# Idle-time matmuls and expert-weight scheduling in the layer-1 wide attention and the expert phases

A Trainium2 kernel in raw Bass, reviewed for correctness before it was run.

## The reference

~~~python
import numpy as np
import jax
import jax.numpy as jnp
def _softmax(x, axis=-1):
    return jax.nn.softmax(x, axis=axis)
def _gelu(x):
    return jax.nn.gelu(x, approximate=True)
def _silu(x):
    return jax.nn.silu(x)
def _sigmoid(x):
    return jax.nn.sigmoid(x)
def _layernorm(x, axis=-1, eps=1e-05):
    m = jnp.mean(x, axis=axis, keepdims=True)
    v = jnp.var(x, axis=axis, keepdims=True)
    return (x - m) / jnp.sqrt(v + eps)
def _scatter_add(tgt, idx, src, axis=0):
    return tgt.at[idx].add(src)
def _segment_sum(src, seg, n):
    return jax.ops.segment_sum(src, seg, n)
kernel_name = 'mk_adaln_d2_jaxref_r8_bf8220'
def setup_inputs(seed: int=0):
    np.random.seed(seed)
    _w = jnp.asarray
    def _L0_attn_setup():
        import jax, jax.numpy as jnp
        import numpy as np
        HIDDEN = 256
        HEADS = 16
        HEAD_DIM = HIDDEN // HEADS
        SCALE = 1.0 / np.sqrt(HEAD_DIM).astype(np.float32)
        key = jax.random.key(seed)
        k1, k2, k3, k4, k5 = jax.random.split(key, 5)
        B, QL = (8, 128)
        NB, BS = (32, 128)
        query = jax.random.normal(k1, (B, QL, HIDDEN), dtype=jnp.float32)
        kv_k = jax.random.normal(k2, (NB, BS, HIDDEN), dtype=jnp.float32)
        kv_v = jax.random.normal(k3, (NB, BS, HIDDEN), dtype=jnp.float32)
        Wq = jax.random.normal(k4, (HIDDEN, HIDDEN), dtype=jnp.float32) * (1.0 / np.sqrt(HIDDEN))
        Wo = jax.random.normal(k5, (HIDDEN, HIDDEN), dtype=jnp.float32) * (1.0 / np.sqrt(HIDDEN))
        return {'query': query, 'kv_k': kv_k, 'kv_v': kv_v, 'Wq': Wq, 'Wo': Wo}
    _L0_attn_in = _L0_attn_setup()
    def _L0_ffn_setup():
        import jax, jax.numpy as jnp
        import numpy as np
        B, S, D, E, FF, TOPK = (4, 256, 256, 8, 64, 2)
        key = jax.random.key(seed)
        k0, k1, k2, k3, k4 = jax.random.split(key, 5)
        x = jax.random.normal(k0, (B, S, D), dtype=jnp.float32)
        router_w = jax.random.normal(k1, (E, D), dtype=jnp.float32) * 0.02
        w1 = jax.random.normal(k2, (E, D, FF), dtype=jnp.float32) * 0.02
        w2 = jax.random.normal(k3, (E, FF, D), dtype=jnp.float32) * 0.02
        w3 = jax.random.normal(k4, (E, D, FF), dtype=jnp.float32) * 0.02
        return {'x': x, 'router_w': router_w, 'w1': w1, 'w2': w2, 'w3': w3}
    _L0_ffn_in = _L0_ffn_setup()
    _L0_c = _w((lambda *s: np.random.randn(*s).astype(np.float32) * 0.05)(1, 256))
    _L0_wmod = _w((lambda *s: np.random.randn(*s).astype(np.float32) * 0.05)(256, 6 * 256) * 256 ** (-0.5))
    def _L1_attn_setup():
        import jax, jax.numpy as jnp
        import numpy as np
        B, SQ, H = (2, 256, 256)
        NH = 16
        HN = H // NH
        key = jax.random.key(seed)
        ks = jax.random.split(key, 6)
        query = jax.random.normal(ks[0], (B, SQ, H), dtype=jnp.float32)
        k_in = jax.random.normal(ks[1], (B, SQ, H), dtype=jnp.float32)
        v_in = jax.random.normal(ks[2], (B, SQ, H), dtype=jnp.float32)
        Wqkv = jax.random.normal(ks[3], (3 * H, H), dtype=jnp.float32) * (1.0 / np.sqrt(H))
        Wproj = jax.random.normal(ks[4], (H, H), dtype=jnp.float32) * (1.0 / np.sqrt(H))
        bproj = jnp.zeros((H,), dtype=jnp.float32)
        return {'query': query, 'key': k_in, 'value': v_in, 'Wqkv': Wqkv, 'Wproj': Wproj, 'bproj': bproj}
    _L1_attn_in = _L1_attn_setup()
    def _L1_ffn_setup():
        import jax, jax.numpy as jnp
        import numpy as np
        B, S, D = (2, 256, 256)
        H, HD = (16, 128)
        E, K, I = (16, 6, 176)
        SI = 352
        EPS = 1e-06
        def rmsnorm(x, w):
            v = jnp.mean(jnp.square(x), axis=-1, keepdims=True)
            return x * jax.lax.rsqrt(v + EPS) * w
        key = jax.random.key(seed)
        ks = jax.random.split(key, 14)
        s = 0.02
        return {'hidden_states': jax.random.normal(ks[0], (B, S, D), jnp.float32), 'ln1_w': jnp.ones((D,), jnp.float32), 'ln2_w': jnp.ones((D,), jnp.float32), 'wq': jax.random.normal(ks[1], (D, H * HD), jnp.float32) * s, 'wk': jax.random.normal(ks[2], (D, H * HD), jnp.float32) * s, 'wv': jax.random.normal(ks[3], (D, H * HD), jnp.float32) * s, 'wo': jax.random.normal(ks[4], (H * HD, D), jnp.float32) * s, 'gate_w': jax.random.normal(ks[5], (E, D), jnp.float32) * s, 'eg_w': jax.random.normal(ks[6], (E, I, D), jnp.float32) * s, 'eu_w': jax.random.normal(ks[7], (E, I, D), jnp.float32) * s, 'ed_w': jax.random.normal(ks[8], (E, D, I), jnp.float32) * s, 'sg_w': jax.random.normal(ks[9], (SI, D), jnp.float32) * s, 'su_w': jax.random.normal(ks[10], (SI, D), jnp.float32) * s, 'sd_w': jax.random.normal(ks[11], (D, SI), jnp.float32) * s}
    _L1_ffn_in = _L1_ffn_setup()
    _L1_c = _w((lambda *s: np.random.randn(*s).astype(np.float32) * 0.05)(1, 256))
    _L1_wmod = _w((lambda *s: np.random.randn(*s).astype(np.float32) * 0.05)(256, 6 * 256) * 256 ** (-0.5))
    _d = {'L0_attn_query': _L0_attn_in['query'], 'L0_attn_kv_k': _L0_attn_in['kv_k'], 'L0_attn_kv_v': _L0_attn_in['kv_v'], 'L0_attn_Wq': _L0_attn_in['Wq'], 'L0_attn_Wo': _L0_attn_in['Wo'], 'L0_ffn_router_w': _L0_ffn_in['router_w'], 'L0_ffn_w1': _L0_ffn_in['w1'], 'L0_ffn_w2': _L0_ffn_in['w2'], 'L0_ffn_w3': _L0_ffn_in['w3'], 'L0_c': _L0_c, 'L0_wmod': _L0_wmod, 'L1_attn_key': _L1_attn_in['key'], 'L1_attn_value': _L1_attn_in['value'], 'L1_attn_Wqkv': _L1_attn_in['Wqkv'], 'L1_attn_Wproj': _L1_attn_in['Wproj'], 'L1_attn_bproj': _L1_attn_in['bproj'], 'L1_ffn_ln1_w': _L1_ffn_in['ln1_w'], 'L1_ffn_ln2_w': _L1_ffn_in['ln2_w'], 'L1_ffn_wq': _L1_ffn_in['wq'], 'L1_ffn_wk': _L1_ffn_in['wk'], 'L1_ffn_wv': _L1_ffn_in['wv'], 'L1_ffn_wo': _L1_ffn_in['wo'], 'L1_ffn_gate_w': _L1_ffn_in['gate_w'], 'L1_ffn_eg_w': _L1_ffn_in['eg_w'], 'L1_ffn_eu_w': _L1_ffn_in['eu_w'], 'L1_ffn_ed_w': _L1_ffn_in['ed_w'], 'L1_ffn_sg_w': _L1_ffn_in['sg_w'], 'L1_ffn_su_w': _L1_ffn_in['su_w'], 'L1_ffn_sd_w': _L1_ffn_in['sd_w'], 'L1_c': _L1_c, 'L1_wmod': _L1_wmod}
    _x0 = _d['L0_attn_query']
    _d['L0_attn_query'] = jax.random.normal(jax.random.fold_in(jax.random.key(seed), 1), (1, 1024, 256), dtype=_x0.dtype)
    del _x0
    return _d
def reference(L0_attn_query, L0_attn_kv_k, L0_attn_kv_v, L0_attn_Wq, L0_attn_Wo, L0_ffn_router_w, L0_ffn_w1, L0_ffn_w2, L0_ffn_w3, L0_c, L0_wmod, L1_attn_key, L1_attn_value, L1_attn_Wqkv, L1_attn_Wproj, L1_attn_bproj, L1_ffn_ln1_w, L1_ffn_ln2_w, L1_ffn_wq, L1_ffn_wk, L1_ffn_wv, L1_ffn_wo, L1_ffn_gate_w, L1_ffn_eg_w, L1_ffn_eu_w, L1_ffn_ed_w, L1_ffn_sg_w, L1_ffn_su_w, L1_ffn_sd_w, L1_c, L1_wmod):
    def _L0_attn_ref(query, kv_k, kv_v, Wq, Wo):
        import jax, jax.numpy as jnp
        import numpy as np
        HIDDEN = 256
        HEADS = 16
        HEAD_DIM = HIDDEN // HEADS
        SCALE = 1.0 / np.sqrt(HEAD_DIM).astype(np.float32)
        B, QL, _ = query.shape
        NB, BS, _ = kv_k.shape
        KV = NB * BS
        Q = (query @ Wq.T).reshape(B, QL, HEADS, HEAD_DIM)
        K = kv_k.reshape(KV, HEADS, HEAD_DIM)
        V = kv_v.reshape(KV, HEADS, HEAD_DIM)
        scores = jnp.einsum('bqhd,khd->bhqk', Q, K) * SCALE
        attn = jax.nn.softmax(scores, axis=-1)
        out = jnp.einsum('bhqk,khd->bqhd', attn, V).reshape(B, QL, HIDDEN)
        return out @ Wo.T
    def _L0_ffn_ref(x, router_w, w1, w2, w3):
        import jax, jax.numpy as jnp
        import numpy as np
        B, S, D, E, FF, TOPK = (4, 256, 256, 8, 64, 2)
        bsz, seq, dim = x.shape
        num_experts = router_w.shape[0]
        x_flat = x.reshape(-1, dim)
        expert_scores = x_flat @ router_w.T
        top_scores, selected = jax.lax.top_k(expert_scores, TOPK)
        top_scores = jax.nn.softmax(top_scores.astype(jnp.float32), axis=-1).astype(x.dtype)
        flat_expert_idx = selected.reshape(-1)
        num_tokens_per_expert = jnp.bincount(flat_expert_idx, length=num_experts)
        sorted_indices = jnp.argsort(flat_expert_idx, stable=True)
        scatter_indices = sorted_indices // TOPK
        x_gathered = x_flat[scatter_indices]
        scores_sorted = top_scores.reshape(-1)[sorted_indices]
        xb = x_gathered.astype(jnp.bfloat16)
        gs = num_tokens_per_expert.astype(jnp.int32)
        w1b = w1.astype(jnp.bfloat16)
        w2b = w2.astype(jnp.bfloat16)
        w3b = w3.astype(jnp.bfloat16)
        x1 = jax.lax.ragged_dot(xb, w1b, gs)
        x3 = jax.lax.ragged_dot(xb, w3b, gs)
        h = jax.nn.silu(x1) * x3
        routed = jax.lax.ragged_dot(h, w2b, gs).astype(x.dtype)
        weighted = routed * scores_sorted[:, None]
        out_flat = jnp.zeros_like(x_flat).at[scatter_indices].add(weighted)
        return out_flat.reshape(bsz, seq, dim)
    def _L1_attn_ref(query, key, value, Wqkv, Wproj, bproj):
        import jax, jax.numpy as jnp
        import numpy as np
        B, SQ, H = (2, 256, 256)
        NH = 16
        HN = H // NH
        b, sq, h = query.shape
        nh, hn = (NH, HN)
        norm = 1.0 / jnp.sqrt(jnp.asarray(hn, query.dtype))
        x = jnp.transpose(query, (1, 0, 2)).reshape(sq * b, h)
        mixed = x @ Wqkv.T
        mixed = mixed.reshape(sq, b, nh, 3, hn)
        q = mixed[..., 0, :]
        k = mixed[..., 1, :]
        v = mixed[..., 2, :]
        q = q.reshape(sq, b * nh, hn).transpose(1, 0, 2)
        k = k.reshape(sq, b * nh, hn).transpose(1, 0, 2)
        v = v.reshape(sq, b * nh, hn).transpose(1, 0, 2)
        attn = jnp.einsum('gqd,gkd->gqk', q, k) * norm
        attn = jax.nn.softmax(attn, axis=-1)
        ctx = jnp.einsum('gqk,gkd->gqd', attn, v)
        ctx = ctx.reshape(nh, b, sq, hn)
        ctx = jnp.transpose(ctx, (2, 1, 0, 3)).reshape(sq * b, h)
        out = ctx @ Wproj.T + bproj
        out = out.reshape(sq, b, h)
        return jnp.transpose(out, (1, 0, 2))
    def _L1_ffn_ref(hidden_states, ln1_w, ln2_w, wq, wk, wv, wo, gate_w, eg_w, eu_w, ed_w, sg_w, su_w, sd_w):
        import jax, jax.numpy as jnp
        import numpy as np
        B, S, D = (2, 256, 256)
        H, HD = (16, 128)
        E, K, I = (16, 6, 176)
        SI = 352
        EPS = 1e-06
        def rmsnorm(x, w):
            v = jnp.mean(jnp.square(x), axis=-1, keepdims=True)
            return x * jax.lax.rsqrt(v + EPS) * w
        b, s, d = hidden_states.shape
        x = hidden_states
        h = rmsnorm(x, ln1_w)
        q = (h @ wq).reshape(b, s, H, HD)
        k = (h @ wk).reshape(b, s, H, HD)
        v = (h @ wv).reshape(b, s, H, HD)
        scores = jnp.einsum('bqhd,bkhd->bhqk', q, k) / np.sqrt(HD).astype(np.float32)
        causal = jnp.tril(jnp.ones((s, s), bool))
        scores = jnp.where(causal, scores, jnp.float32(-1000000000.0))
        attn = jax.nn.softmax(scores, axis=-1)
        ao = jnp.einsum('bhqk,bkhd->bqhd', attn, v).reshape(b, s, H * HD) @ wo
        x = x + ao
        h = rmsnorm(x, ln2_w)
        t = h.reshape(-1, d)
        T = t.shape[0]
        logits = t @ gate_w.T
        probs = jax.nn.softmax(logits, axis=-1)
        topv, topi = jax.lax.top_k(probs, K)
        topv = topv / jnp.sum(topv, axis=-1, keepdims=True)
        cw = jnp.zeros((T, E), t.dtype).at[jnp.arange(T)[:, None], topi].add(topv)
        g = jnp.einsum('td,eid->eti', t, eg_w)
        u = jnp.einsum('td,eid->eti', t, eu_w)
        hh = jax.nn.silu(g) * u
        routed = jnp.einsum('eti,edi,te->td', hh, ed_w, cw)
        shared = jax.nn.silu(t @ sg_w.T) * (t @ su_w.T) @ sd_w.T
        out = x + (routed + shared).reshape(b, s, d)
        return out
    x = L0_attn_query
    mod = (_silu(L0_c) @ L0_wmod).reshape(L0_c.shape[0], 6, 1, -1)
    sa, ca, ga, sb, cb, gb = (mod[:, 0], mod[:, 1], mod[:, 2], mod[:, 3], mod[:, 4], mod[:, 5])
    ga = (2 * (ga >= 0) - 1) * jnp.maximum(jnp.abs(ga), 0.25)
    gb = (2 * (gb >= 0) - 1) * jnp.maximum(jnp.abs(gb), 0.25)
    h = _layernorm(x, axis=-1) * (1 + ca) + sa
    x = x + ga * _L0_attn_ref(h, L0_attn_kv_k, L0_attn_kv_v, L0_attn_Wq, L0_attn_Wo)
    h = _layernorm(x, axis=-1) * (1 + cb) + sb
    x = x + gb * _L0_ffn_ref(h, L0_ffn_router_w, L0_ffn_w1, L0_ffn_w2, L0_ffn_w3)
    mod = (_silu(L1_c) @ L1_wmod).reshape(L1_c.shape[0], 6, 1, -1)
    sa, ca, ga, sb, cb, gb = (mod[:, 0], mod[:, 1], mod[:, 2], mod[:, 3], mod[:, 4], mod[:, 5])
    ga = (2 * (ga >= 0) - 1) * jnp.maximum(jnp.abs(ga), 0.25)
    gb = (2 * (gb >= 0) - 1) * jnp.maximum(jnp.abs(gb), 0.25)
    h = _layernorm(x, axis=-1) * (1 + ca) + sa
    x = x + ga * _L1_attn_ref(h, L1_attn_key, L1_attn_value, L1_attn_Wqkv, L1_attn_Wproj, L1_attn_bproj)
    h = _layernorm(x, axis=-1) * (1 + cb) + sb
    x = x + gb * _L1_ffn_ref(h, L1_ffn_ln1_w, L1_ffn_ln2_w, L1_ffn_wq, L1_ffn_wk, L1_ffn_wv, L1_ffn_wo, L1_ffn_gate_w, L1_ffn_eg_w, L1_ffn_eu_w, L1_ffn_ed_w, L1_ffn_sg_w, L1_ffn_su_w, L1_ffn_sd_w)
    return x
_drawn_inputs = setup_inputs
def setup_inputs(seed=0):
    import zlib
    import numpy as np
    out = dict(_drawn_inputs(seed))
    spreads = {'L1_attn_bproj': (0.0, 1.699), 'L1_ffn_ln1_w': (1.0, 0.6), 'L1_ffn_ln2_w': (1.0, 0.6)}
    factors = {'L0_attn_kv_k': 8.0,
     'L0_attn_kv_v': 8.0,
     'L0_attn_Wq': 8.0,
     'L0_attn_Wo': 8.0,
     'L0_ffn_router_w': 8.0,
     'L0_ffn_w1': 8.0,
     'L0_ffn_w2': 8.0,
     'L0_ffn_w3': 8.0,
     'L0_c': 7.41,
     'L0_wmod': 7.815,
     'L1_attn_Wqkv': 2.789,
     'L1_attn_Wproj': 2.75,
     'L1_ffn_wq': 8.0,
     'L1_ffn_wk': 8.0,
     'L1_ffn_wv': 8.0,
     'L1_ffn_wo': 8.0,
     'L1_ffn_gate_w': 8.0,
     'L1_ffn_eg_w': 8.0,
     'L1_ffn_eu_w': 8.0,
     'L1_ffn_ed_w': 8.0,
     'L1_ffn_sg_w': 8.0,
     'L1_ffn_su_w': 8.0,
     'L1_ffn_sd_w': 8.0}
    for name, (base, spread) in spreads.items():
        noise = np.random.default_rng([zlib.crc32(name.encode()), seed]).standard_normal(out[name].shape)
        drawn = base * np.exp(spread * noise) if base else spread * noise
        out[name] = jnp.asarray(drawn.astype(out[name].dtype))
    for name, factor in factors.items():
        out[name] = (out[name] * factor).astype(out[name].dtype)
    return out
~~~

## The kernel before

This version passed the check below.

Parts that the change does not touch are left out, as marked.

~~~python
from contextlib import ExitStack
import numpy as np
import concourse.bass as bass
from concourse import mybir
F32 = mybir.dt.float32
BF16 = mybir.dt.bfloat16
F32R = mybir.dt.float32r
ALU = mybir.AluOpType
ACT = mybir.ActivationFunctionType
AX = mybir.AxisListType
P = 128
T = 1024
TT = T // P
D = 256
DC = D // P
H = 16
HD = 16
QH = 512
STRIP = 64
MROWS = 3
LOW_K, MROW = 32, 48
SROWS = MROW + MROWS
QMAX_ROWS = STRIP + SROWS
class Room:
# ... lines 25 to 27 left out
    def end(self):
        for s in self.cleared:
            self.nc.release_semaphore(s)
        numbers = [s.num for s in self.sems]
        self.nc.clear_and_free_semaphores(self.sems)
        self.cleared[:] = [self.nc.alloc_semaphore(name=f"{self.tag}_held{n}", num=n) for n in numbers]
    def sb(self, name, shape, dt=F32):
        return self.ctx.enter_context(self.nc.sbuf_tensor(f"{self.tag}_{name}", shape, dt))
    def sem(self, name):
        self.sems.append(self.nc.alloc_semaphore(name=f"{self.tag}_{name}"))
# ... lines 38 to 40 left out
CLEARED = []
# ... lines 42 to 48 left out
DIRECT = (H - 2, H - 1)
class Merge:
    PARTS = ((0, 8, 0), (8, DIRECT[0], 1))
    PIECES = ((0, 8), (8, 12), (12, DIRECT[0]))
    STEPS = 20
    PAIRS = 12
# ... lines 55 to 169 left out
    def select(self, dve):
        by_strip = self.ident[:, :].rearrange("p (g r) -> p r g", r=32)
        for n in range(2):
            dve.tensor_reduce(self.w_direct[:, n, D:D + 1], by_strip[:, HD:HD + 1, :], AX.X, ALU.add).then_inc(self.sel_ready, 1)
    def reciprocals(self, dve, n):
        rows = self.den_rows(n)
# ... lines 176 to 229 left out
class Attention:
# ... lines 231 to 383 left out
    def make_pick(self, dve):
# ... lines 385 to 387 left out
        low = self.pick[:, 1, :].rearrange("p (g r) -> p g r", r=STRIP)[:, :, HD:2 * HD]
        dve.tensor_copy(high, one.broadcast_to([HD, 4, HD])).then_inc(self.pick_ready, 1)
        dve.tensor_copy(low, one.broadcast_to([HD, 2, HD])).then_inc(self.pick_ready, 1)
    def prepare(self, block):
        @block.gpsimd
# ... lines 393 to 397 left out
    def run(self, block, load_q, load_kr, q_loads, merge, projection, stats, front=None, weights=None, low_weights=None):
# ... lines 399 to 736 left out
        def _(dve):
            def first_pass_chunk(n):
# ... lines 739 to 748 left out
                dve.tensor_reduce(self.max_part[:, u % 2, qt, ch:ch + 1],
                                  psum[:, 2 * (n % 2):2 * (n % 2) + 2, :], AX.XY, ALU.max).then_inc(self.s1_free, 1)
                if c == steps - 1:
                    dve.wait_ge(self.s1_free, n + 1)
# ... lines 753 to 791 left out
        def _(act):
# ... lines 793 to 801 left out
            def load_table():
                act.wait_ge(self.zeros_ready, 1)
                act.activation(self.one[:, :], self.zeros[:, 0:1], ACT.Exp).then_inc(self.table_loaded, 1)
            def put_first_queries(half, bank):
                act.wait_ge(self.q_set, 1)
# ... lines 807 to 816 left out
            else:
# ... lines 818 to 827 left out
                projection.values(act)
            act.wait_ge(self.table_loaded, 1)
            put_row(0)
            for u in range(us):
                for j in range(nkt):
# ... lines 833 to 840 left out
                    act.activation(self.probs[:, p % self.pring, :], psum[:, self.bank_of(self.filling(j)), :],
                                   ACT.Exp).then_inc(self.exp_done, 1)
            if self.long:
                take_sums(us - 1)
            act.activation(self.one[:, :], self.zeros[:, 0:1], ACT.Sqrt).then_inc(self.table_loaded, 1)
            act.wait_ge(self.table_loaded, 2)
LN_EPS = 1e-5
RMS_EPS = 1e-6
class LowWeights:
    def __init__(self, nc, ctx, router_dram, gate_dram, up_dram, down_dram):
        def sb(name, shape, dt=F32):
            return ctx.enter_context(nc.sbuf_tensor(f"low_{name}", shape, dt))
# ... lines 853 to 885 left out
class Front:
    COL_BANK = 6
    ROWS = ((6, 0, 2, 5), (7, 0, 5, 5), (8, 0, 3, 7), (9, 0, 4, 7), (11, 1, 0, 6), (12, 1, 1, 6), (13, 1, 2, 4), (14, 1, 5, 4), (16, 1, 3, 7), (17, 1, 4, 7))
# ... lines 889 to 920 left out
    def register(self, block, attention, c_dram, wmod_dram, ident_dram, x_dram, extra_dram, extra, wq_dram):
# ... lines 922 to 968 left out
        def _(dve):
            done = [0]
            def step(ins, n=1):
                done[0] += n
                ins.then_inc(self.steps, 1)
                dve.wait_ge(self.steps, done[0])
            dve.memset(self.ones_bf[:, :], 1.0).then_inc(self.ones_ready, 1)
            dve.memset(self.ones[:, :], 1.0).then_inc(self.ones_ready, 1)
            dve.wait_ge(self.exp_ready, 1)
            dve.tensor_scalar(self.c_exp[:, :], self.c_exp[:, :], 1.0, None, ALU.add).then_inc(self.silu_steps, 1)
            dve.wait_ge(self.silu_steps, 1)
# ... lines 980 to 1010 left out
        def _(act):
            act.wait_ge(self.c_loaded, 16)
            act.activation(self.c_exp[:, :], self.c[:, :], ACT.Exp, scale=-1.0).then_inc(self.exp_ready, 1)
            act.wait_ge(self.exp_ready, 1)
            act.wait_ge(self.ones_ready, 2)
            act.activation(self.root[:, :], self.ones[:, 0:1], ACT.Sqrt).then_inc(self.root_table, 1)
# ... lines 1017 to 1102 left out
def load_all(eng, loads, loaded):
    for dst, src in loads:
        eng.dma_start(dst, src).then_inc(loaded, 16)
    if loads:
        eng.wait_ge(loaded, 16 * len(loads))
def keep_busy(pe, psum, ident_bf, n, bank=7):
    for _ in range(n):
        pe.matmul(psum[:, bank, 0:P], ident_bf[:, :], ident_bf[:, :], start=True, stop=True)
# ... lines 1111 to 1256 left out
            dve.wait_ge(self.high_done, n + 1)
            dve.scalar_tensor_tensor(self.lows[i][:, c, cut], self.psum[:, 4 + n % 4, :], 0.25 if i == 0 else 1.0, self.highs[i][:, c, cut],
                                     ALU.mult, ALU.subtract).then_inc(self.low_done, 1)
def rank_experts(dve, scores, n_exp, s, above, rank, best, e, steps, done, less_ready):
    def step(ins):
        done[0] += 1
        ins.then_inc(steps, 1)
        dve.wait_ge(steps, done[0])
    step(dve.tensor_copy(s[:, :, :].rearrange("p t e -> p (t e)"), scores))
    step(dve.tensor_reduce(best[:, :], s[:, :, :], AX.X, ALU.max))
    dve.tensor_tensor(e[:, :, :], s[:, :, :], best[:, :].unsqueeze(2).broadcast_to([P, TT, n_exp]),
                      ALU.subtract).then_inc(less_ready, 1)
    for e_at in range(n_exp):
        for lo, hi, op in ((0, e_at, ALU.is_ge), (e_at, n_exp, ALU.is_gt)):
            if lo < hi:
                dve.tensor_tensor(above[:, :, e_at, lo:hi], s[:, :, lo:hi], s[:, :, e_at:e_at + 1].broadcast_to([P, TT, hi - lo]),
                                  op).then_inc(steps, 1)
                done[0] += 1
    dve.wait_ge(steps, done[0])
    step(dve.tensor_reduce(rank[:, :, :], above[:, :, :, :], AX.X, ALU.add))
def best_softmax(dve, n_exp, top, rank, e, total, steps, done, exp_ready, cw_ready):
    def step(ins):
        done[0] += 1
        ins.then_inc(steps, 1)
        dve.wait_ge(steps, done[0])
    step(dve.tensor_scalar(rank[:, :, :], rank[:, :, :], float(top), None, ALU.is_lt))
    dve.wait_ge(exp_ready, 1)
    step(dve.tensor_tensor(e[:, :, :], e[:, :, :], rank[:, :, :], ALU.mult))
    step(dve.tensor_reduce(total[:, :], e[:, :, :], AX.X, ALU.add))
    step(dve.reciprocal(total[:, :], total[:, :]))
    dve.tensor_tensor(e[:, :, :], e[:, :, :], total[:, :].unsqueeze(2).broadcast_to([P, TT, n_exp]),
                      ALU.mult).then_inc(cw_ready, 1)
def experts_low(nc, psum, h_t, h_bf, scale_col, bias_col, weights, ident, ident_bf, gate, x, stats):
    ff, hid, n_exp, top = 64, 512, 8, 2
    mt = hid // P
    with ExitStack() as ctx:
        normal = Normal(Room(nc, ctx, "n1", CLEARED))
        r = Room(nc, ctx, "low", CLEARED)
        s = r.sb("s", [P, TT, n_exp])
        above = r.sb("above", [P, TT, n_exp, n_exp])
        rank = r.sb("rank", [P, TT, n_exp])
        best = r.sb("best", [P, TT])
        e = r.sb("e", [P, TT, n_exp])
        total = r.sb("total", [P, TT])
        one = r.sb("one", [P, 2])
        w_router, w_bf, w2 = weights.router, weights.up, weights.down
        x1 = r.sb("x1", [P, 2, hid], BF16)
# ... lines 1304 to 1308 left out
        add = r.sb("add", [P, 2, 2 * D])
        s_full, steps, less_ready, exp_ready, cw_ready, one_set, table_loaded = (
            r.sem(n) for n in ("s_full", "steps", "less_ready", "exp_ready", "cw_ready", "one_set", "table_loaded"))
        full, x1_done, x3_done, silu_done = (r.sem(n) for n in ("full", "x1_done", "x3_done", "silu_done"))
        hid_done, hw_done, turned, hid_hi, hid_lo = (r.sem(n) for n in ("hid_done", "hw_done", "turned", "hid_hi", "hid_lo"))
# ... lines 1314 to 1323 left out
        def _(pe):
# ... lines 1325 to 1351 left out
            for t in range(TT):
                if t % 4 == 0:
                    normal.half_ready(pe, t // 4)
                for k in range(DC):
                    mm = pe.matmul(psum[:, 0, t * n_exp:(t + 1) * n_exp], h_t[:, k, t * P:(t + 1) * P], w_router[:, k, :],
                                   start=(k == 0), stop=(k == DC - 1))
            mm.then_inc(s_full, 1)
            up(0)
            up(1)
            keep_busy(pe, psum, ident_bf, 50)
            for t in range(TT + 1):
                if t < TT:
# ... lines 1364 to 1369 left out
        def _(act):
# ... lines 1371 to 1385 left out
            act.wait_ge(one_set, 1)
            act.activation(one[:, 1:2], one[:, 0:1], ACT.Exp).then_inc(table_loaded, 1)
            act.wait_ge(less_ready, 1)
            act.activation(e[:, :, :], e[:, :, :], ACT.Exp).then_inc(exp_ready, 1)
            take_hidden(0)
            silu(0)
            take_hidden(1)
            silu(1)
            for t in range(TT):
                high(t)
                if t + 2 < TT:
                    take_hidden(t + 2)
                    silu(t + 2)
            act.activation(one[:, 1:2], one[:, 0:1], ACT.Sqrt).then_inc(table_loaded, 1)
            act.wait_ge(table_loaded, 2)
        @block.vector
        def _(dve):
            def weigh(t):
# ... lines 1404 to 1409 left out
                dve.tensor_tensor(hid_w[:, t % 2, :].rearrange("p (e f) -> p e f", f=ff), hid_bf[:, t % 2, :].rearrange("p (e f) -> p e f", f=ff),
                                  e[:, t, :].unsqueeze(2).broadcast_to([P, n_exp, ff]), ALU.mult).then_inc(hw_done, 1)
            def low(t):
                dve.wait_ge(hid_hi, t + 1)
# ... lines 1414 to 1418 left out
                    dve.wait_ge(x_done, i - 1)
                dve.tensor_tensor(add[:, i % 2, :].rearrange("p (a n) -> p a n", n=D),
                                  psum[:, y_bank(i), :].rearrange("p (a n) -> p a n", n=D),
                                  gate.unsqueeze(1).broadcast_to([P, 2, D]), ALU.mult).then_inc(add_done, 1)
                dve.wait_ge(add_done, i + 1)
                dve.tensor_tensor(x[:, 2 * i:2 * i + 2, :], x[:, 2 * i:2 * i + 2, :],
                                  add[:, i % 2, :].rearrange("p (a n) -> p a n", n=D), ALU.add).then_inc(x_done, 1)
            def statistics(i):
                dve.wait_ge(x_done, i + 1)
                for t in (2 * i, 2 * i + 1):
                    dve.bn_stats(stats[:, t, :], x[:, t, :]).then_inc(stats_done, 1)
            dve.memset(one[:, 0:1], 0.0).then_inc(one_set, 1)
            for i in range(2):
                normal.half_ready(dve, i)
                dve.tensor_copy(h_bf[:, :, i * 512:(i + 1) * 512], h_t[:, :, i * 512:(i + 1) * 512]).then_inc(cast, 1)
            dve.wait_ge(s_full, 1)
            done = [0]
            rank_experts(dve, psum[:, 0, 0:TT * n_exp], n_exp, s, above, rank, best, e, steps, done, less_ready)
            best_softmax(dve, n_exp, top, rank, e, total, steps, done, exp_ready, cw_ready)
            dve.wait_ge(cw_ready, 1)
            for t in range(TT):
                weigh(t)
                if t > 0:
                    low(t - 1)
                if t >= 3 and t % 2 == 1:
                    add_pair((t - 3) // 2)
            low(TT - 1)
            for i in range(TT // 2 - 1):
                statistics(i)
            add_pair(TT // 2 - 1)
            statistics(TT // 2 - 1)
            dve.wait_ge(stats_done, TT)
            dve.wait_ge(cast, 2)
FH, FD = 16, 128
EXPERTS, TOP, HIDDEN = 16, 6, 176
SHARED = 2 * HIDDEN
UNITS = EXPERTS * HIDDEN + SHARED
UT = -(-UNITS // P)
PARTS = [(0, 0), (0, 1), (1, 0)]
FF_SCALE = 1.0 / float(np.sqrt(np.float32(FD)))
class WideWeights:
    def __init__(self, nc, ctx, qk_dram, wv_dram, wo_dram):
        def sb(name, shape, dt=F32):
            return ctx.enter_context(nc.sbuf_tensor(f"wide_{name}", shape, dt))
# ... lines 1463 to 1493 left out
def wide_attention(nc, psum, x, stats, scale_row, bias_row, scale_col, weights, mask_dram, ident, ident_bf, x2, rstd2, loads):
# ... lines 1495 to 1500 left out
    pieces = len(plan)
    slots = TT
    head_slots = 8
    iters = FH // 2
    wn = 2 * DC * FD
    with ExitStack() as ctx:
# ... lines 1507 to 1520 left out
        junk = r.sb("junk", [P, 2, D])
        one = r.sb("one", [P, 1])
        xn = probs[:, :, :].rearrange("p a n -> p (a n)").rearrange("p (t n) -> p t n", n=D)
        den = r.sb("den", [P, 2, TT])
# ... lines 1525 to 1540 left out
        def bank_pair(i):
            return psum[:, 2 * (i % 2):2 * (i % 2) + 2, :].rearrange("p a n -> p (a n)")
        def walk(eng, slot):
            many = 4 * slots
            for p in range(head_slots):
# ... lines 1546 to 1594 left out
        def _(pool):
# ... lines 1596 to 1607 left out
            def split_wo(it, h):
                split(it, h, 2, wo, h % 2, wo_in, D, wo_loaded, wo_hi, wo_lo,
                      (wo_full, it * slots + 4 * (h - 1)))
            for first, count in ((qk_hi, 2), (qk_lo, 2), (wv_hi, 1), (wv_lo, 1), (wo_hi, 2), (wo_lo, 2)):
                pool.sem_inc(first, count)
# ... lines 1613 to 1619 left out
        def _(pe):
# ... lines 1621 to 1642 left out
            def scores(it, h, i):
                par, n = h % 2, (i + 1) * P
                if 8 * h + i >= 2:
                    pe.wait_ge(exp_done, it * (2 * slots) + (slots * h + i - 1))
                if i == 0 or i == 4:
                    pe.wait_ge(proj_lo, it * pieces + max(pieces_to("q", h, i // 4), pieces_to("k", h, i // 4)))
# ... lines 1649 to 1653 left out
            def turn(it, h, i):
                pe.wait_ge(exp_done, it * (2 * slots) + (slots * h + i + 1))
                for part in range(turned_banks(i)):
                    if h > 0 or i > 4 * part:
                        pe.wait_ge(pt_lo, it * (2 * turned_head) + (turned_to(h, i - 1, part) if i > 4 * part else turned_to(h - 1, slots - 1, part)))
                    for j in range(4 * part, min(4 * part + 4, i + 1)):
                        mm = pe.transpose(psum[:, 4 + part, (j % 4) * P:(j % 4 + 1) * P],
                                          probs[:, i % 2, j * P:(j + 1) * P], ident[:, :])
                    mm.then_inc(turned, 1)
            def times_v(it, h, half):
                par = h % 2
                if h > 0 or half > 0:
                    pe.wait_ge(wo_taken, it * (2 * slots) + (slots * h + 4 * half))
                pe.wait_ge(pt_lo, it * (2 * turned_head) + turned_to(h, 4 * half + 3, half))
                pe.wait_ge(proj_lo, it * pieces + pieces_to("v", h, 1 + 2 * half))
# ... lines 1669 to 1673 left out
            def times_wo(it, h, pair):
# ... lines 1675 to 1677 left out
                else:
                    pe.wait_ge(wo_taken, it * (2 * slots) + (slots * h + 2 * pair))
                if pair == 0:
                    pe.wait_ge(wo_lo, it * 2 + (h + 1))
                for n in range(2):
                    at = (2 * (pair % 2) + n) * P
                    mm = product(psum[:, 7, n * D:(n + 1) * D], lambda a: ao[:, a, at:at + P], lambda b: wo[:, par, b, :], True, True)
                mm.then_inc(wo_full, 1)
            def slot(it, p, n):
                tile, piece, past, use = tile_of(p, n), piece_in(p, n), tile_of(p - 2, n), bank7(p, n)
                if tile:
                    scores(it, *tile)
                if use and use[1] == "av":
                    times_v(it, use[0], use[2])
                if piece:
                    project(it, *piece)
                if past:
                    turn(it, *past)
                if use and use[1] == "wo":
                    times_wo(it, use[0], use[2])
            keep_busy(pe, psum, ident_bf, 105)
            for t in range(TT):
                if t % 2 == 0:
                    pe.wait_ge(even_ready, t // 2 + 1)
                else:
                    pe.wait_ge(odd_ready, t // 2 + 1)
                for c in range(DC):
                    mm = pe.transpose(psum[:, 2 * c + t // 4, (t % 4) * P:(t % 4 + 1) * P], xn[:, t, c * P:(c + 1) * P], ident[:, :])
                mm.then_inc(turned_t, 1)
            keep_busy(pe, psum, ident_bf, 25)
            pe.wait_ge(t_lo, DC)
            for n, what in enumerate("qk"):
                project(0, n, what, 0, 0, 6 + n)
            pe.wait_ge(t_lo, 2 * DC)
            walk(pe, slot)
            keep_busy(pe, psum, ident_bf, 15, 4)
        def piece_of(what, h, at, part):
            if what == "v":
# ... lines 1716 to 1723 left out
        def _(act):
# ... lines 1725 to 1732 left out
            def slot(it, p, n):
                tile, piece, past, use = tile_of(p - 1, n), piece_in(p - 1, n), tile_of(p - 3, n), bank7(p - 1, n)
                if piece:
                    take_projection(it, *piece)
                if past:
                    take_turned(it, *past)
                if use and use[1] == "av":
                    act.wait_ge(av_full, it * 4 + (2 * use[0] + use[2] + 1))
                    act.activation(ao[:, 0, :], psum[:, 7, :], ACT.Copy).then_inc(ao_hi, 1)
                if tile:
                    h, i = tile
                    act.wait_ge(max_ready, it * (2 * slots) + (slots * h + i + 1))
                    act.activation(probs[:, i % 2, 0:(i + 1) * P], bank_pair(i)[:, 0:(i + 1) * P], ACT.Exp,
                                   bias=neg_max[:, i:i + 1], accum_out=den[:, h % 2, i:i + 1]).then_inc(exp_done, 1)
            act.wait_ge(var_ready, 1)
# ... lines 1748 to 1774 left out
            high(0)
            act.activation(one[:, :], zero[:, :], ACT.Exp).then_inc(table_loaded, 1)
            act.wait_ge(table_loaded, 1)
            high(1)
            for n, what in enumerate("qk"):
                take_projection(0, n, what, 0, 0, 6 + n)
            walk(act, slot)
            act.activation(one[:, :], zero[:, :], ACT.Sqrt).then_inc(last_table, 1)
            act.wait_ge(last_table, 1)
            for t in range(TT):
                act.wait_ge(wo_taken, (FH - 1) * slots + t + 1)
                if t >= 2:
                    act.wait_ge(last_squared, t - 1)
# ... lines 1788 to 1791 left out
        def _(dve):
# ... lines 1793 to 1796 left out
            def add_wo(it, h, pair):
                par = h % 2
                dve.wait_ge(wo_full, it * slots + (4 * h + pair + 1))
                if pair % 2 == 0:
                    dve.wait_ge(rec_done, it * 4 + (2 * h + pair // 2 + 1))
# ... lines 1802 to 1805 left out
            def invert(it, h, half):
                dve.wait_ge(exp_done, it * (2 * slots) + (slots * h + 4 * (half + 1)))
                cut = slice(4 * half, 4 * (half + 1))
                dve.reciprocal(rec[:, h % 2, cut], den[:, h % 2, cut]).then_inc(rec_done, 1)
# ... lines 1810 to 1813 left out
            def slot(it, p, n):
                tile, piece, past, use = tile_of(p - 1, n), piece_in(p - 1, n), tile_of(p - 3, n), bank7(p - 1, n)
                if tile:
                    h, i = tile
                    dve.wait_ge(sc_full, it * (2 * slots) + (slots * h + i + 1))
                    last = bank_pair(i)[:, i * P:(i + 1) * P]
                    dve.tensor_tensor(last, last, mask[:, :], ALU.add).then_inc(masked, 1)
                    dve.wait_ge(masked, it * (2 * slots) + (slots * h + i + 1))
                    dve.tensor_reduce(neg_max[:, i:i + 1], bank_pair(i)[:, 0:(i + 1) * P], AX.X, ALU.max,
                                      negate=True).then_inc(max_ready, 1)
# ... lines 1824 to 1827 left out
                if use and use[1] == "av":
                    dve.wait_ge(ao_hi, it * 4 + (2 * use[0] + use[2] + 1))
                    dve.tensor_tensor(ao[:, 1, :], psum[:, 7, :], ao[:, 0, :], ALU.subtract).then_inc(ao_lo, 1)
                    invert(it, use[0], use[2])
# ... lines 1832 to 1884 left out
def experts_high(nc, psum, x2, rstd, scale_col, h_t, w_router, gu_in, dn_in, gu_dram, down_dram, cw_dram, ident, ident_bf, gate, x, out_dram):
# ... lines 1886 to 1896 left out
    with ExitStack() as ctx:
# ... lines 1898 to 1926 left out
        cw_ready, cw_turned, cw_steps, cw_stored = (r.sem(n) for n in ("cw_ready", "cw_turned", "cw_steps", "cw_stored"))
        one_set, table_loaded = r.sem("one_set"), r.sem("table_loaded")
        block = r.block()
        def walk(eng, position, between):
            for k in range(head_pos):
                position(0, k)
                if k in between:
                    between[k]()
            with eng.Fori(0, iters) as it:
                for k in range(head_pos, head_pos + 4):
                    position(it, k)
            for k in range(head_pos + 4 * iters, n_pos):
                position(0, k)
        @block.sync
        def _(sp):
# ... lines 1942 to 1970 left out
        def _(pe):
            def down(it, k):
# ... lines 1973 to 1983 left out
                mm.then_inc(down_done, 1)
            def position(it, k):
                tile, half = place(k)
                par = tile % 2
# ... lines 1988 to 1999 left out
                    for c in range(DC):
                        for n, (a, b) in enumerate(PARTS):
                            at = (i * DC + c) * P
                            mm = pe.matmul(psum[:, 2 * (k % 2) + i, :], gu[:, par, a, at:at + P],
                                           t_parts[:, b, c, half * 512:(half + 1) * 512],
                                           start=(c == 0 and n == 0), stop=(c == DC - 1 and n == len(PARTS) - 1))
                mm.then_inc(gu_full, 1)
                if k == n_pos - 1:
                    down(it, k - 1)
                elif k >= lag:
                    down(it, k - lag)
                if k == n_pos - 2:
                    down(it, k - 1)
            def turn_weights():
                pe.wait_ge(cw_ready, 1)
                for t in range(TT):
                    mm = pe.transpose(psum[0:n_exp, 5 + 2 * (t // 4), (t % 4) * P:(t % 4 + 1) * P], e[:, t, :], ident[:, :])
                mm.then_inc(cw_turned, 1)
            keep_busy(pe, psum, ident_bf, 45, 0)
            for t in range(TT):
                if t % 2 == 0:
                    pe.wait_ge(even_ready, t // 2 + 1)
                else:
                    pe.wait_ge(odd_ready, t // 2 + 1)
                for c in range(DC):
                    mm = pe.transpose(psum[:, 4 + 2 * c + t // 4, (t % 4) * P:(t % 4 + 1) * P], xn[:, t, c * P:(c + 1) * P], ident[:, :])
                mm.then_inc(turned_t, 1)
            keep_busy(pe, psum, ident_bf, 12, 0)
            for half in range(2):
                pe.wait_ge(h_act, half + 1)
                pe.wait_ge(h_dve, half + 1)
                for t in range(4 * half, 4 * half + 4):
                    for k in range(DC):
                        mm = pe.matmul(psum[:, 3, t * n_exp:(t + 1) * n_exp], h_t[:, k, t * P:(t + 1) * P], w_router[:, k, :],
                                       start=(k == 0), stop=(k == DC - 1))
            mm.then_inc(s_full, 1)
            walk(pe, position, {2: turn_weights})
            def turn_results(half):
                pe.wait_ge(y_taken, DC * (half + 1))
                for t in range(4 * half, 4 * half + 4):
                    for c in range(DC):
                        mm = pe.transpose(psum[:, t // 2, (t % 2) * D + c * P:(t % 2) * D + (c + 1) * P],
                                          y_t[:, c, t * P:(t + 1) * P], ident[:, :])
                    mm.then_inc(y_turned, 1)
            turn_results(0)
            down(0, n_pos - 1)
            turn_results(1)
        @block.scalar
        def _(act):
            def split_gu(it, n):
                if n >= 1:
                    act.wait_ge(w_loaded[n % 2], it * 32 + 32 * ((n + 1) // 2))
                if n >= 2:
                    act.wait_ge(gu_full, it * 4 + (2 * n - 2))
# ... lines 2054 to 2058 left out
            def take_results(half):
                act.wait_ge(down_done, n_pos - 2 + 2 * half)
                for c in range(DC):
                    act.activation(y_t[:, c, half * 512:(half + 1) * 512], psum[:, 4 + 2 * c + half, :], ACT.Copy).then_inc(y_taken, 1)
            def position(it, k):
                act.wait_ge(gu_full, it * 4 + (k + 1))
                act.activation(silu[:, k % 2, :], psum[:, 2 * (k % 2), :], ACT.Silu).then_inc(silu_done, 1)
# ... lines 2066 to 2075 left out
                if k == n_pos - 2:
                    take_results(0)
            def silu_table(n):
                act.activation(one[:, 1:2], one[:, 0:1], ACT.Silu).then_inc(table_loaded, 1)
                act.wait_ge(table_loaded, n)
            def exponentials():
                act.wait_ge(less_ready, 1)
                act.activation(e[:, :, :], e[:, :, :], ACT.Exp).then_inc(exp_ready, 1)
                silu_table(2)
            for t in range(1, TT, 2):
                act.activation(xn[:, t, :], x2[:, t, :], ACT.Copy, scale=rstd[:, t:t + 1]).then_inc(odd_ready, 1)
            split_gu(0, 0)
            for half in range(2):
                act.wait_ge(turned_t, 4 * half + 4)
                act.activation(h_t[:, 0, half * 512:(half + 1) * 512], psum[:, 4 + half, :], ACT.Copy, scale=scale_col[:, 0:1]).then_inc(h_act, 1)
            for half in range(2):
                act.wait_ge(h_dve, half + 1)
                for c in range(DC):
                    act.activation(t_parts[:, 0, c, half * 512:(half + 1) * 512], psum[:, 4 + 2 * c + half, :], ACT.Copy,
                                   scale=scale_col[:, c:c + 1]).then_inc(t_hi, 1)
            split_dn(0, 0)
            act.wait_ge(one_set, 1)
            silu_table(1)
            walk(act, position, {0: exponentials})
            take_results(1)
        @block.gpsimd
        def _(pool):
            def split(it, n):
                par = n % 2
                pool.wait_ge(gu_hi, it * 2 + (n + 1))
                pool.tensor_tensor(gu[:, par, 1, :], gu_in[:, par, :], gu[:, par, 0, :], ALU.subtract).then_inc(gu_lo, 1)
                pool.wait_ge(dn_hi, it * 2 + (n + 1))
                pool.tensor_tensor(dn[:, par, 1, :], dn_in[:, par, :], dn[:, par, 0, :], ALU.subtract).then_inc(dn_lo, 1)
            pool.memset(cw_t[:, :], 1.0).then_inc(cw_steps, 1)
            pool.memset(one[:, 0:1], 0.0).then_inc(one_set, 1)
            def residual(i):
                tiles = slice(2 * i, 2 * i + 2)
                pool.tensor_tensor(x2[:, tiles, :], x2[:, tiles, :], gate.unsqueeze(1).broadcast_to([P, 2, D]), ALU.mult).then_inc(x2_gated, 1)
                pool.wait_ge(x2_gated, i + 1)
                pool.tensor_tensor(x[:, tiles, :], x[:, tiles, :], x2[:, tiles, :], ALU.add).then_inc(x2_added, 1)
            for n in range(3):
                split(0, n)
# ... lines 2118 to 2125 left out
        @block.vector
        def _(dve):
            def position(it, k):
                tile, half = place(k)
                par = tile % 2
                dve.wait_ge(silu_done, it * 4 + (k + 1))
                if k < free:
                    dve.tensor_tensor(hid[:, k % 2, :], silu[:, k % 2, :], psum[:, 2 * (k % 2) + 1, :], ALU.mult).then_inc(hid_done, 1)
                else:
                    dve.tensor_tensor(prod[:, k % 2, :], silu[:, k % 2, :], psum[:, 2 * (k % 2) + 1, :], ALU.mult).then_inc(prod_done, 1)
                    if half == 0:
                        dve.wait_ge(cw_loaded[par], it * 32 + 32 * (tile // 2))
                    dve.wait_ge(prod_done, it * 4 + (k + 1 - free))
                    dve.tensor_tensor(hid[:, k % 2, :], prod[:, k % 2, :], cw[:, par, half * 512:(half + 1) * 512], ALU.mult).then_inc(hid_done, 1)
                dve.wait_ge(hid_hi, it * 4 + (k + 1))
                dve.tensor_tensor(hid_parts[:, k % 4, 1, :], hid[:, k % 2, :], hid_parts[:, k % 4, 0, :], ALU.subtract).then_inc(hid_lo, 1)
            done = [0]
            def weights():
                best_softmax(dve, n_exp, top, rank, e, total, steps, done, exp_ready, cw_ready)
            def take_weights():
                dve.wait_ge(cw_turned, 1)
                dve.wait_ge(cw_steps, 1)
                for half in range(2):
                    dve.tensor_copy(cw_t[0:n_exp, half * 512:(half + 1) * 512], psum[0:n_exp, 5 + 2 * half, :]).then_inc(cw_steps, 1)
            for t in range(0, TT, 2):
                dve.tensor_scalar(xn[:, t, :], x2[:, t, :], rstd[:, t:t + 1], None, ALU.mult).then_inc(even_ready, 1)
            for half in range(2):
                dve.wait_ge(turned_t, 4 * half + 4)
                dve.tensor_scalar(h_t[:, 1, half * 512:(half + 1) * 512], psum[:, 6 + half, :], scale_col[:, 1:2], None, ALU.mult).then_inc(h_dve, 1)
            for half in range(2):
                for c in range(DC):
                    dve.wait_ge(t_hi, DC * half + c + 1)
                    cut = slice(half * 512, (half + 1) * 512)
                    dve.scalar_tensor_tensor(t_parts[:, 1, c, cut], psum[:, 4 + 2 * c + half, :], scale_col[:, c:c + 1], t_parts[:, 0, c, cut],
                                             ALU.mult, ALU.subtract).then_inc(t_lo, 1)
            dve.wait_ge(s_full, 1)
            rank_experts(dve, psum[:, 3, 0:TT * n_exp], n_exp, s, above, rank, best, e, steps, done, less_ready)
            walk(dve, position, {0: weights, 1: take_weights})
            dve.wait_ge(x2_added, TT // 2)
            for i in range(TT // 2):
# ... lines 2166 to 2171 left out
def adaln_two_layers(nc, i, out):
    CLEARED.clear()
    with ExitStack() as ctx:
        def sb(name, shape, dt=F32):
            return ctx.enter_context(nc.sbuf_tensor(name, shape, dt))
        def scratch(name, shape, dt=F32):
            return nc.dram_tensor(name, shape, dt, kind="Internal").ap()
        psum = ctx.enter_context(nc.psum_tensor("psum", [P, 8, 512], F32))
# ... lines 2180 to 2198 left out
        with ExitStack() as part:
            with ExitStack() as core:
                low_weights.semaphores(nc, core)
                attention = Attention(nc, core, psum, ident, ident_bf, "a0", nk0 // P, 3, o0, i["k0"], i["v0"])
                q_high = core.enter_context(nc.sbuf_tensor("q_high", [P, DC, T], F32R))
                q_low = core.enter_context(nc.sbuf_tensor("q_low", [P, DC, T], F32R))
# ... lines 2205 to 2208 left out
                wq = core.enter_context(nc.sbuf_tensor("wq", [P, DC, 1, D], F32))
# ... lines 2210 to 2214 left out
        with ExitStack() as part:
            h_bf = part.enter_context(nc.sbuf_tensor("h_bf", [P, DC, T], BF16))
            experts_low(nc, psum, h_t, h_bf, mod_col[:, 6:8], mod_col[:, 4:6], low_weights, ident, ident_bf, gates[:, 1, :], x, stats)
        low_part.close()
        with ExitStack() as part:
            weights = WideWeights(nc, part, i["wqk2"], i["wv2"], i["wo2"])
            with ExitStack() as core:
                weights.semaphores(nc, core)
                v_sb = core.enter_context(nc.sbuf_tensor("v_sb", [P, H, TT, HD], F32))
                attention = Attention(nc, core, psum, ident, ident_bf, "a1", T // P, 4, o1, v_sb=v_sb)
                q_high, q_low, k_high, k_low = (core.enter_context(nc.sbuf_tensor(f"{n}1", [P, DC, T], F32R))
# ... lines 2226 to 2231 left out
                with ExitStack() as front:
                    wqkv = front.enter_context(nc.sbuf_tensor("wqkv", [P, DC, 3, D], F32))
# ... lines 2234 to 2242 left out
            x2 = part.enter_context(nc.sbuf_tensor("x2", [P, TT, D], F32))
            rstd2 = part.enter_context(nc.sbuf_tensor("rstd2", [P, TT], F32))
            gu_in = part.enter_context(nc.sbuf_tensor("gu_in", [P, 2, 2 * DC * P], F32))
            dn_in = part.enter_context(nc.sbuf_tensor("dn_in", [P, 2, D], F32))
            w_router = part.enter_context(nc.sbuf_tensor("w_router1", [P, DC, EXPERTS], F32))
# ... lines 2248 to 2286 left out
def kernel(**inputs):
# ... lines 2288 to 2291 left out
    aps = {k: nc.dram_tensor(f"in_{k}", v.shape, mybir.dt.from_np(v.dtype), kind="ExternalInput").ap()
           for k, v in arrays.items()}
    out = nc.dram_tensor("out", (T, D), F32, kind="ExternalOutput").ap()
# ... lines 2295 to 2298 left out
~~~

## The change

The change removes idle gaps around the layer-1 attention and expert phases. It keeps the tensor engine's clock warm with discarded matmuls before the late output projections and between router matmuls, and shortens the warm-up run ahead of the experts. The rank reduction moves out of `rank_experts` into `best_softmax`, so the first expert position need not wait for it. The scalar engine now evaluates the router exponentials before its position walk, so it switches activation tables before the walk and no more inside it.

~~~diff
--- before.py
+++ after.py
@@ -1271,15 +1271,15 @@
             if lo < hi:
                 dve.tensor_tensor(above[:, :, e_at, lo:hi], s[:, :, lo:hi], s[:, :, e_at:e_at + 1].broadcast_to([P, TT, hi - lo]),
                                   op).then_inc(steps, 1)
                 done[0] += 1
-    dve.wait_ge(steps, done[0])
-    step(dve.tensor_reduce(rank[:, :, :], above[:, :, :, :], AX.X, ALU.add))
-def best_softmax(dve, n_exp, top, rank, e, total, steps, done, exp_ready, cw_ready):
+def best_softmax(dve, n_exp, top, above, rank, e, total, steps, done, exp_ready, cw_ready):
     def step(ins):
         done[0] += 1
         ins.then_inc(steps, 1)
         dve.wait_ge(steps, done[0])
+    dve.wait_ge(steps, done[0])
+    step(dve.tensor_reduce(rank[:, :, :], above[:, :, :, :], AX.X, ALU.add))
     step(dve.tensor_scalar(rank[:, :, :], rank[:, :, :], float(top), None, ALU.is_lt))
     dve.wait_ge(exp_ready, 1)
     step(dve.tensor_tensor(e[:, :, :], e[:, :, :], rank[:, :, :], ALU.mult))
     step(dve.tensor_reduce(total[:, :], e[:, :, :], AX.X, ALU.add))
@@ -1433,9 +1433,9 @@
                 dve.tensor_copy(h_bf[:, :, i * 512:(i + 1) * 512], h_t[:, :, i * 512:(i + 1) * 512]).then_inc(cast, 1)
             dve.wait_ge(s_full, 1)
             done = [0]
             rank_experts(dve, psum[:, 0, 0:TT * n_exp], n_exp, s, above, rank, best, e, steps, done, less_ready)
-            best_softmax(dve, n_exp, top, rank, e, total, steps, done, exp_ready, cw_ready)
+            best_softmax(dve, n_exp, top, above, rank, e, total, steps, done, exp_ready, cw_ready)
             dve.wait_ge(cw_ready, 1)
             for t in range(TT):
                 weigh(t)
                 if t > 0:
@@ -1693,8 +1693,10 @@
                     project(it, *piece)
                 if past:
                     turn(it, *past)
                 if use and use[1] == "wo":
+                    if p >= 2 * slots + 4:
+                        keep_busy(pe, psum, ident_bf, 22 if use[2] == 2 else 16, 0)
                     times_wo(it, use[0], use[2])
             keep_busy(pe, psum, ident_bf, 105)
             for t in range(TT):
                 if t % 2 == 0:
@@ -2014,9 +2016,9 @@
                 pe.wait_ge(cw_ready, 1)
                 for t in range(TT):
                     mm = pe.transpose(psum[0:n_exp, 5 + 2 * (t // 4), (t % 4) * P:(t % 4 + 1) * P], e[:, t, :], ident[:, :])
                 mm.then_inc(cw_turned, 1)
-            keep_busy(pe, psum, ident_bf, 45, 0)
+            keep_busy(pe, psum, ident_bf, 18, 0)
             for t in range(TT):
                 if t % 2 == 0:
                     pe.wait_ge(even_ready, t // 2 + 1)
                 else:
@@ -2031,9 +2033,11 @@
                 for t in range(4 * half, 4 * half + 4):
                     for k in range(DC):
                         mm = pe.matmul(psum[:, 3, t * n_exp:(t + 1) * n_exp], h_t[:, k, t * P:(t + 1) * P], w_router[:, k, :],
                                        start=(k == 0), stop=(k == DC - 1))
-            mm.then_inc(s_full, 1)
+                    if t == TT - 1:
+                        mm.then_inc(s_full, 1)
+                    keep_busy(pe, psum, ident_bf, 2, 0)
             walk(pe, position, {2: turn_weights})
             def turn_results(half):
                 pe.wait_ge(y_taken, DC * (half + 1))
                 for t in range(4 * half, 4 * half + 4):
@@ -2094,10 +2098,12 @@
                     act.activation(t_parts[:, 0, c, half * 512:(half + 1) * 512], psum[:, 4 + 2 * c + half, :], ACT.Copy,
                                    scale=scale_col[:, c:c + 1]).then_inc(t_hi, 1)
             split_dn(0, 0)
             act.wait_ge(one_set, 1)
-            silu_table(1)
-            walk(act, position, {0: exponentials})
+            act.activation(one[:, 1:2], one[:, 0:1], ACT.Exp).then_inc(table_loaded, 1)
+            act.wait_ge(table_loaded, 1)
+            exponentials()
+            walk(act, position, {})
             take_results(1)
         @block.gpsimd
         def _(pool):
             def split(it, n):
@@ -2140,9 +2146,9 @@
                 dve.wait_ge(hid_hi, it * 4 + (k + 1))
                 dve.tensor_tensor(hid_parts[:, k % 4, 1, :], hid[:, k % 2, :], hid_parts[:, k % 4, 0, :], ALU.subtract).then_inc(hid_lo, 1)
             done = [0]
             def weights():
-                best_softmax(dve, n_exp, top, rank, e, total, steps, done, exp_ready, cw_ready)
+                best_softmax(dve, n_exp, top, above, rank, e, total, steps, done, exp_ready, cw_ready)
             def take_weights():
                 dve.wait_ge(cw_turned, 1)
                 dve.wait_ge(cw_steps, 1)
                 for half in range(2):
~~~

## The check

The check is the build for the chip, then a run in the instruction-level simulator with its race detector on. The run must end, and the outputs must be finite and agree with the reference within bounds. The ways it can end:

A. it passes
B. a data race: two accesses to the same memory (SBUF, PSUM or DRAM) that nothing orders, a PSUM bank conflict among them
C. a semaphore race: a wait that different increments can meet, or an increment or clear that is not ordered with a wait and can change what the wait sees
D. deadlock or hang: instructions wait on each other for ever, whether the build finds the cycle, the simulator stops, or the run times out
E. NaN or inf turns up in an output or on the way
F. wrong values: finite, but they differ from the reference by more than the check allows
G. a read of memory that was never written or still holds another tile's data, or an access out of bounds
H. the build refuses the kernel: no space, an operand or instruction that the hardware rules do not allow, or a check of the builder such as low-precision accumulation
I. the chip stops the program with an error

## The review, before the run

**Fillers in `wide_attention`, the riskiest edit.** `keep_busy(pe, psum, ident_bf, 22 if use[2] == 2 else 16, 0)` writes `psum[:, 0, 0:P]` and waits for nothing. Bank 0 is a score bank: `bank_pair(i)` is banks 0 and 1 for even `i`. The vector engine masks and reduces that pair and the scalar engine exponentiates it. The only guard is `p >= 2 * slots + 4`, that is `p >= 20`. So the question is which trips reach 20.

The bounds of `walk` are not shown, but other lines pin them down.
- The head runs `range(head_slots)`, so p = 0..7.
- One trip covers two heads, since counts advance by `it * (2 * slots)`. That is 16 consecutive values of p.
- `times_v` skips its wait for h = 0, half 0, and `turn` skips its wait for h = 0, i = 4 at p = 6. These unguarded first uses must stay in the head.
- The rolled body is therefore almost certainly p = 8..23 with `many = 4 * slots`, under which `tile_of` keeps giving tiles past 16.

Now the late projections. Tile (1, 7) is scored at p = 15 and turned at p = 17, and the scalar engine takes it in its slot 18. The second `av` of head 1 then falls near p = 19, and its `wo` pairs 2 and 3 from p = 20. The `use[2] == 2` branch agrees with this. Those pairs belong to every trip, so the condition holds inside the rolled loop as well as in the drain.

At p = 20 in the rolled body, the tensor engine runs `scores(it, 2, 4)`, writing 640 columns into banks 0 and 1. It then runs `turn` for tile (2, 2), which waits only for that tile's `exp_done`. Then 22 matmuls overwrite columns 0..127 of bank 0.

The vector engine's `tensor_reduce` and the scalar engine's Exp over `bank_pair(4)` still have to read those columns. The next wait protecting bank 0 is in `scores` for tile (2, 6), which is later. Pair 3 has the same exposure if tile (2, 4) is still being read.

The Trainium skill's "PSUM — Partial Sum Buffer" page says engines on one bank and quadrant must be ordered by semaphore. It also says a tensor-engine write against a vector or scalar read there is a collision. Here nothing orders them, and the scores would become identity values as well.

In the drain the same filler is safe. No tiles are scored after p = 15, and `turn` of tile (1, 7) at p = 17 has already waited for the last exponential.

**Router fillers in `experts_high`.** They write bank 0 while the router uses bank 3. Bank 0 is next written by position 0 on the same engine, and its readers wait for `gu_full`. `s_full` is still incremented once, on the final router matmul. Safe.

**Rank reduction.** `rank_experts` leaves `done[0]` counting every comparison, and `best_softmax` opens with `dve.wait_ge(steps, done[0])`. Both callers pass `above`. Position 0 touches `silu`, `hid` and `hid_parts`, and no visible line reuses `above`. Safe.

**Scalar engine order.** `exponentials()` waits for `less_ready`, which needs `s_full`. That needs `h_act` and `h_dve`, and the vector engine reaches it after `t_hi`. All the scalar-side increments precede the new call, so there is no cycle. Position 0 on the vector engine waits for `silu_done`, which no longer sits ahead of the exponentials but does not feed them.

`table_loaded` is 1 after the new Exp and 2 after `silu_table(2)`. The two writes of `one[:, 1:2]` are separated by a wait. `e` is written before `less_ready` and multiplied after `exp_ready`.

**Shapes, space, numerics.** No new buffers or dtypes appear. `ident_bf` is long initialised, so there is no unwritten read. The softmax arithmetic is unchanged.

**Least trusted place:** the guard `p >= 2 * slots + 4`, which tests the slot index but not whether this is the final drain. The `n` argument would tell the two apart. Doubt remains only because the loop bounds are inferred.

A 12%, B 80%, C 1%, D 1%, E 1%, F 4%, G 0.5%, H 0.3%, I 0.2%.

Forecast: B.

## The result

The version failed with a data race.

~~~text
PsumBankConflict: PSUM bank conflict (core 0): DVE READ(psum) and the earlier PE WRITE(psum) both use PSUM bank 0, partitions 0-31, and nothing orders them: the earlier instruction is PE instruction #6559 and engine DVE is only synchronized with PE instructions through #6531. Two engines may not access one 2048-byte PSUM bank within the same 32-partition quadrant at the same time, reads included and whether or not their bytes overlap (here partitions 0-127 on PE and 0-127 on DVE): the bank is one single-ported RAM per partition and the hardware does not arbitrate. On trn2 the NEFF runs to completion and NRT reports TRAINIUM_NC_ERROR_TYPE_PSUM_COLLISION (NRT_EXEC_COMPLETED_WITH_ERR, code 1004), a colliding read can return corrupted data and a colliding Activation or DVE write is mostly dropped; measured for every pairing of a PE write, an Activation read or write and a DVE read or write in one block, clean across quadrants and across banks. Order the two with a semaphore wait, or put them on different banks. (neuron-cc's scheduler fences such pairs, in a pass concourse does not run; Tile serializes the accesses to each PSUM bank.)
Prior Instruction I-16850 :  PE Matmult out=[dt.float32@psum_set:[[4096, 128], [1, 128]]] in=[dt.bfloat16@ident_bf_set:[[128, 128], [1, 128]], dt.bfloat16@ident_bf_set:[[128, 128], [1, 128]]] start_tensor_calc=True stop_tensor_calc=True tile_size=(128, 128) tile_position=(0, 0) 
Current Instruction I-18144 : DVE TensorReduce wait:S[wide_masked]>=R[DVE_tmp_18139] out=[dt.float32@wide_neg_max_set+4:[[8, 128], [1, 1]]] in=[dt.float32@psum_set:[[4096, 128], [1, 640]]] op=AluOpType.max axis=AxisListType.X negate=True  update:S[wide_max_ready]++1
~~~

## The repair

A later version passed the same check. Against the failing version:

~~~diff
--- before.py
+++ after.py
@@ -1688,20 +1688,20 @@
                 if tile:
                     scores(it, *tile)
                 if use and use[1] == "av":
                     times_v(it, use[0], use[2])
                 if piece:
                     project(it, *piece)
                 if past:
                     turn(it, *past)
                 if use and use[1] == "wo":
-                    if p >= 2 * slots + 4:
-                        keep_busy(pe, psum, ident_bf, 22 if use[2] == 2 else 16, 0)
+                    if n == 2 * slots and p >= n + 4:
+                        keep_busy(pe, psum, ident_bf, 22 if use[2] == 2 else 16, 4)
                     times_wo(it, use[0], use[2])
             keep_busy(pe, psum, ident_bf, 105)
             for t in range(TT):
                 if t % 2 == 0:
                     pe.wait_ge(even_ready, t // 2 + 1)
                 else:
                     pe.wait_ge(odd_ready, t // 2 + 1)
                 for c in range(DC):
                     mm = pe.transpose(psum[:, 2 * c + t // 4, (t % 4) * P:(t % 4 + 1) * P], xn[:, t, c * P:(c + 1) * P], ident[:, :])
~~~

## Why

The fault is the filler added to `slot` in `wide_attention`:

`if p >= 2 * slots + 4:`
`keep_busy(pe, psum, ident_bf, 22 if use[2] == 2 else 16, 0)`

`keep_busy` issues matmuls into `psum[:, bank, 0:P]` with no wait. The last argument is 0, so the fillers write columns 0..127 of bank 0. That bank belongs to the scores. `bank_pair(i)` returns banks 0 and 1 for even `i`, and the vector engine's mask and maximum and the scalar engine's Exp all work on it.

With `slots = TT = 8` the guard is `p >= 20`. It tests the slot index alone, and that index reaches 20 in the rolled body as well as in the drain. The loop bounds are not printed, but the message supports this in two ways. The reduce waits on `S[wide_masked]>=R[DVE_tmp_18139]`, a count held in a register, as a rolled loop needs. It is also a score tile still to be read after a filler at p >= 20, and past the loop, with `n` = 2 * slots, no tile should be scored from p = 16 on.

The operands identify the tile. The reduce reads `[1, 640]` from the start of `psum`, and (i + 1) * 128 = 640 gives i = 4; its output sits at offset 4 of `neg_max`. The earlier instruction multiplies `ident_bf` by `ident_bf` into columns 0..127 of bank 0, so it is a filler.

The order of events in such a slot follows from the code.
- The tensor engine runs `scores(it, *tile)` for i = 4, filling bank 0 and part of bank 1.
- `turn` for an earlier tile waits for that tile's `exp_done` and, through `pt_lo`, for earlier transposes to be taken; neither covers the new tile.
- The `wo` branch then issues the fillers into bank 0.
- Meanwhile the vector engine waits for `sc_full`, adds the mask and reduces.

`sc_full` says only that the scores have been written. It orders the reduce after the scores, not against anything issued later. The tool says the same: the filler is PE instruction #6559, while DVE is synchronized only through #6531, 28 instructions earlier. The wait in `scores` that protects bank 0 comes two tiles later, after the fillers.

The fillers start a fresh group, so they would also replace 128 columns of scores with identity entries. The run stopped at the conflict, before any comparison of values.

In the repair, the condition `n == 2 * slots and p >= n + 4` removes the fault. The line `many = 4 * slots` in `walk` suggests that the head and the rolled body pass that value as `n`, so `n` equals 2 * slots only after the loop. By the tile count (16 heads of 8 tiles, less 8 in the head and 16 in each trip) the slots after the loop would still score the last eight tiles, at p = 8..15, but none at p >= n. This is a cure: the writer no longer runs while bank 0 holds live scores.

The change of bank from 0 to 4 would not have cured it alone (not run). Bank 4 receives the transposes from `turn`, and in the rolled loop a filler there would follow `turn` in the same slot while its result was still to be read. In the drain bank 4 is idle by then, because `times_v` waits on `pt_lo` for the last turned tile. Bank 0 also appears idle there, since the last `turn` waited for the final `exp_done`. Whether the new guard with bank 0 would pass was not run.

The rank reduction, the scalar engine's table order, the shorter warm-up and the router fillers have nothing to do with the fault. The passing version keeps them unchanged.

The loop bounds and the bodies of `tile_of` and `bank7` are left out above.

## On a chip

Yes, it would do harm. The tool message and the Trainium skill's page "PSUM — Partial Sum Buffer" both say that a tensor-engine write against a vector-engine read in one bank and quadrant at the same time raises a collision error, ends with status 1004 and can return wrong data. By the code, a filler that lands before the reduce or the Exp also replaces scores with identity entries, so the attention would be wrong even without an exact overlap in time.

## The review in hindsight

The review was right, and its account matches the message closely. The deciding step was to ask which trips reach the guard: "So the question is which trips reach 20." It inferred from `head_slots`, the `it * (2 * slots)` counts and the unguarded first uses that the rolled body covers p = 20. It then named tile i = 4 with 640 columns and the vector engine's `tensor_reduce`, which is the instruction in the report.

It also separated the drain from the loop and noted that `n` would tell the two apart. Its finding that the bank 0 filler is safe in the drain was not run, since the repair also moved the filler to bank 4. The repair tests exactly that argument.

The loop bounds were inferred rather than read, and the review said so. No step in it is contradicted by the run, though `turn` also waits on `pt_lo`, which the review left out and which does not cover the new tile.

## What to carry to other kernels

When discarded matmuls are added to fill idle time, treat them as real PSUM writes: for the chosen bank, find every read or write by another engine and the wait that orders it before or after the filler, and check that nothing still needed lies where the filler writes and that no accumulation group is open in that bank. In a software-pipelined loop, check that a guard meant for the drain is false in the rolled body, because the same slot index can occur in both with new tiles already in flight. A wait that says data is ready orders the reader after its producer only; it gives no protection from a later write by the same producing engine.
